# A change to a kernel

A Trainium2 kernel in Tile. Each change is traced through the code before it is run; then its result is given, and at the end why.

## The inputs

From the reference program:

~~~python
kernel_name = 'mk_xattn_ffn_d1_seqx_r8_18c863'
~~~

The reference program's inputs, by name, type and shape:

~~~text
x: float32 [8, 128, 512]
ctx_4096: float32 [8, 128, 512]
mask_1x1xSxS2_bk0: bool [1, 1, 128, 128]
L0_xattn_Wq: float32 [512, 4096]
L0_xattn_Wk: float32 [512, 1024]
L0_xattn_Wv: float32 [512, 1024]
L0_xattn_Wo: float32 [4096, 512]
L0_ffn_w1: float32 [1376, 512]
L0_ffn_w2: float32 [1376, 512]
L0_ffn_w3: float32 [512, 1376]
~~~

## The kernel

This version passes the check below.

~~~python
import math
from contextlib import ExitStack
import numpy as np
import concourse.bass as bass
import concourse.tile as tile
from concourse import mybir
from concourse.masks import make_identity
from concourse._compat import with_exitstack
F32 = mybir.dt.float32
F32R = mybir.dt.float32r
BF16 = mybir.dt.bfloat16
I32 = mybir.dt.int32
U8 = mybir.dt.uint8
AF = mybir.ActivationFunctionType
ALU = mybir.AluOpType
AX = mybir.AxisListType
P = 128
B, T, D = 8, 128, 512
NH, NKV, HD = 32, 8, 128
G = NH // NKV
H = 1376
KT = D // P
NHT = (H + P - 1) // P
EPS = 1e-5
ATTN_MULT = 0.08838834764831845
CAP = 30.0
BLK = 64
NF4 = np.array(
    [-1.0, -0.6961928009986877, -0.5250730514526367, -0.39491748809814453,
     -0.28444138169288635, -0.18477343022823334, -0.09105003625154495, 0.0,
     0.07958029955625534, 0.16093020141124725, 0.24611230194568634,
     0.33791524171829224, 0.44070982933044434, 0.5626170039176941,
     0.7229568362236023, 1.0], dtype=np.float32)
BOUNDS = (NF4[:-1] + NF4[1:]) * np.float32(0.5)
BIG = 2.0 ** 100
NEG = [i for i in range(15) if NF4[i] < 0]
POS = [i for i in range(15) if NF4[i + 1] > 0]
def tables():
    e = np.arange(0, HD, 2, dtype=np.float32)
    inv = (np.float32(1.0) / np.float32(10000.0) ** (e / np.float32(HD))).astype(np.float32)
    phase = np.arange(T, dtype=np.float32)[:, None] * inv[None, :]
    phase = np.tile(phase, (1, 2)).T
    cos, sin = np.cos(phase).astype(np.float32), np.sin(phase).astype(np.float32)
    sgn = sin.copy()
    sgn[:HD // 2] *= -1
    bias = np.array([np.nextafter(BOUNDS[i], np.float32(np.inf)) if i in NEG else -BOUNDS[i]
                     for i in range(15)] + [0], dtype=np.float32) * np.float32(BIG)
    return (np.ascontiguousarray(np.stack([cos, sgn])),
            np.ascontiguousarray(np.broadcast_to(bias, (P, 16))))
@with_exitstack
def block_kernel(ctx: ExitStack, tc: tile.TileContext, x, ctxt, mask, wq, wk, wv, wo, w1, w2, w3,
                 rope_tab, nf_bias, out):
    nc = tc.nc
    V, S, Q, E = nc.vector, nc.scalar, nc.gpsimd, nc.tensor
    cp = ctx.enter_context(tc.tile_pool(name="const", bufs=1))
    dram = ctx.enter_context(tc.tile_pool(name="dram", bufs=1, space=bass.MemoryType.DRAM))
    ps = ctx.enter_context(tc.tile_pool(name="ps", bufs=2, space=bass.MemoryType.PSUM))
    tp = ctx.enter_context(tc.tile_pool(name="tp", bufs=2))
    nf = ctx.enter_context(tc.tile_pool(name="nf", bufs=2))
    xp = ctx.enter_context(tc.tile_pool(name="xp", bufs=2))
    ctx.enter_context(tc.manual_schedule())
    def bank(tag, name):
        shape = [P, 1024 if tag == "pv" else 512]
        return ps.tile(shape, F32, tag=tag, name=name, bufs=2 if tag == "q" else 1)[:, :512]
    w12t_d = dram.tile([NHT, 2, P, 2, KT, P], F32, name="w12t_d")
    kr_d = dram.tile([NKV, 2, P, 512], F32, name="kr_d")
    v_d = dram.tile([NKV, P, B, HD], F32, name="v_d")
    dq3_d = dram.tile([P, 4 * H], F32, name="dq3_d")
    ident = cp.tile([P, P], F32, name="ident")
    make_identity(nc, ident)
    warm = bank("pv", "warm")
    for k in range(16):
        E.transpose(warm[:, k % 4 * P:(k % 4 + 1) * P], ident, ident)
    tab = cp.tile([P, 2, T], F32, name="tab")
    bias = cp.tile([P, 16], F32, name="bias")
    acc = [cp.tile([P, D], F32, name=f"acc{b}") for b in range(B)]
    def rsqrt(v, y, n, name):
        i = tp.tile([P, n], I32, tag="rs_i", name=f"i_{name}")
        t = tp.tile([P, n], F32, tag="rs_t", name=f"t_{name}")
        V.tensor_single_scalar(i, v.bitcast(I32), 1, op=ALU.logical_shift_right)
        V.tensor_scalar(y.bitcast(I32), i, -1.0, float(0x5F3759DF), ALU.mult, ALU.add)
        for _ in range(4):
            V.tensor_tensor(t, y, y, ALU.mult)
            V.scalar_tensor_tensor(t, t, -0.5, v, ALU.mult, ALU.mult)
            V.scalar_tensor_tensor(y, t, 1.5, y, ALU.add, ALU.mult)
    class LayerNorm:
        def __init__(self, bs, name):
            self.bs, self.name = list(bs), name
            self.mv = tp.tile([P, len(self.bs), 2], F32, tag="ln_mv", name=f"mv_{name}")
        def sums(self, b):
            st = tp.tile([P, 6], F32, tag="ln_st", name=f"st_{self.name}_{b}")
            V.bn_stats(st, acc[b])
            V.bn_aggr(self.mv[:, self.bs.index(b)], st)
        def finish(self):
            n = len(self.bs)
            self.y = tp.tile([P, n], F32, tag="ln_y", name=f"y_{self.name}")
            v = tp.tile([P, n], F32, tag="ln_v", name=f"v_{self.name}")
            V.tensor_single_scalar(v, self.mv[:, :, 1], EPS, op=ALU.add)
            rsqrt(v, self.y, n, self.name)
        def rows(self, b, tag="xn"):
            i = self.bs.index(b)
            xn = tp.tile([P, D], F32, tag=tag, name=f"xn_{self.name}_{b}")
            V.tensor_scalar(xn, acc[b], self.mv[:, i, 0:1], self.y[:, i:i + 1], ALU.subtract, ALU.mult)
            return xn
    def split(hi, lo, src, engine):
        S.copy(hi, src)
        engine.tensor_tensor(lo, src, hi, ALU.subtract)
    def transposed(hi, lo, src, name, tag):
        pt = bank(tag, f"pt_{name}")
        for k in range(KT):
            E.transpose(pt[:, k * P:(k + 1) * P], src[:, k * P:(k + 1) * P], ident)
        return lambda: split(hi, lo, pt.rearrange("p (k t) -> p k t", k=KT), V)
    def product(out, pairs):
        n = len(pairs)
        for i, ((ah, al), (bh, bl)) in enumerate(pairs):
            E.matmul(out, ah, bl, start=i == 0, stop=False)
            E.matmul(out, ah, bh, start=False, stop=False)
            E.matmul(out, al, bh, start=False, stop=i == n - 1)
    class Unit:
        def __init__(self, i):
            self.i, self.h, self.u = i, i if i < NHT else None, i - NHT
            self.n = 1024 if i < NHT else min(1024, 4 * H - self.u * 1024)
            self.nb = self.n // BLK
        def load(self):
            w = self.w = nf.tile([P, 1024], F32, tag="nf_w", name=f"w_{self.i}")[:, :self.n]
            if self.h is None:
                lo = self.u * 1024
                nc.sync.dma_start(w, w3.rearrange("(p e) h -> p (e h)", e=4)[:, lo:lo + self.n])
                return
            rows = slice(self.h * P, min(H, self.h * P + P))
            n = rows.stop - rows.start
            if n < P:
                Q.memset(w, 0.0)
            for j, src in enumerate((w1, w2)):
                nc.sync.dma_start(w[:n, j * D:(j + 1) * D], src[rows])
        def blocks(self, ap):
            return ap.rearrange("p (b k) -> p b k", k=BLK)
        def each(self, ap):
            return ap.unsqueeze(2).to_broadcast([P, self.nb, BLK])
        def scale(self):
            self.a = nf.tile([P, 16], F32, tag="nf_a", name=f"na_{self.i}")[:, :self.nb]
            r = self.r = nf.tile([P, 16], F32, tag="nf_r", name=f"nr_{self.i}")[:, :self.nb]
            V.tensor_reduce(self.a, self.blocks(self.w), AX.X, ALU.max, apply_absolute_value=True)
            V.tensor_single_scalar(r, self.a, 2.0 ** -126, op=ALU.max)
            V.reciprocal(r, r)
        def normalize(self):
            w = self.blocks(self.w)
            Q.tensor_tensor(w, w, self.each(self.r), ALU.mult)
        def bound(self, i):
            m = nf.tile([P, 1024], BF16, tag="nf_m", name=f"nm_{self.i}_{i}", bufs=3)[:, :self.n]
            up = i in POS
            S.activation(m, self.w, AF.Relu, bias=bias[:, i:i + 1], scale=BIG if up else -BIG)
            step = float(NF4[i + 1] - NF4[i])
            if i == NEG[-1]:
                self.c = ps.tile([P, 1024], F32, tag="c", name=f"nc_{self.i}", bufs=1)[:, :self.n]
                V.tensor_single_scalar(self.c, m, step, op=ALU.min)
            else:
                V.scalar_tensor_tensor(self.c, m, step, self.c, ALU.min,
                                       ALU.subtract if i == POS[0] else ALU.add)
        def finish(self):
            V.tensor_tensor(self.blocks(self.w), self.blocks(self.c), self.each(self.a), ALU.mult)
            if self.h is None:
                lo = self.u * 1024
                nc.sync.dma_start(dq3_d[:, lo:lo + self.n], self.w)
            else:
                to_store.extend(lambda tag, j=j: self.store(j, tag) for j in range(2))
        def store(self, j, tag):
            t = nf.tile([P, 2, KT, P], F32R, tag="nf_t", name=f"dqt_{self.h}_{j}")
            ready = transposed(t[:, 0], t[:, 1], self.w[:, j * D:(j + 1) * D], f"h{self.h}_{j}", tag)
            def later():
                ready()
                nc.sync.dma_start(w12t_d[self.h, j], t.bitcast(F32))
            stored.append(later)
    to_store, stored = [], []
    units = [Unit(i) for i in range(NHT + 6)]
    def quantize():
        for i, u in enumerate(units):
            for k, b in enumerate(NEG[::-1] + POS):
                u.bound(b)
                if i + 1 < len(units):
                    if k == 9 and i > 0:
                        units[i + 1].load()
                    if k == 12:
                        units[i + 1].scale()
                    if k == 13:
                        units[i + 1].normalize()
                if k == 14:
                    u.finish()
                yield
    stream = quantize()
    def pump(n):
        for _ in range(n):
            next(stream, None)
    def store(tag):
        if to_store:
            to_store.pop(0)(tag)
    def end_store():
        if stored:
            stored.pop()()
    def wide(name, pool=xp):
        return pool.tile([P, 2, KT, 512], F32R, tag="wide", name=name)
    wp = ctx.enter_context(tc.tile_pool(name="wp", bufs=2))
    a1 = ctx.enter_context(tc.tile_pool(name="a1", bufs=1))
    with ExitStack() as c1:
        xT = [wide(f"xT_{i}") for i in range(2)]
        cosq = a1.tile([P, T], F32, name="cosq")
        sgnq = a1.tile([P, T], F32, name="sgnq")
        mt = a1.tile([P, T], F32, name="mt")
        qr = {}
        raw_pool = []
        early = list(acc)
        def stage(src, shape, name):
            if early:
                raw = early.pop(0)
            else:
                raw = raw_pool[-1].tile([P, 512], F32, tag="raw", name=f"raw_{name}", bufs=3 if len(raw_pool) > 1 else 4)
            if len(shape) == 3:
                raw = raw.rearrange("p (k n) -> p k n", k=shape[1])
            nc.sync.dma_start(raw, src)
            return raw
        def columns(w, h, name):
            raw = stage(w[h], [P, KT, HD], name)
            t = wp.tile([P, 2, KT, HD], F32R, tag="wq", name=name, bufs=6)
            return t, lambda: split(t[:, 0], t[:, 1], raw, V if name == "wk_0" else Q)
        def rope(dst, src, cos, sgn, name, c=None):
            hd = HD // 2
            every = lambda ap: ap.unsqueeze(1).to_broadcast([P, 4, T])
            src4 = src.rearrange("p (b t) -> p b t", t=T)
            c = src4 if c is None else c
            s = tp.tile([P, 4, T], F32, tag="t2", name=f"rs_{name}")
            S.copy(s[:hd], src4[hd:])
            S.copy(s[hd:], src4[:hd])
            V.tensor_tensor(c, src4, every(cos), ALU.mult)
            Q.tensor_tensor(s, s, every(sgn), ALU.mult)
            return lambda: V.tensor_tensor(dst, c, s, ALU.add)
        wqt, todo = {}, {}
        def load_q(kv, g):
            wqt[kv, g], todo["q", kv, g] = columns(wq, kv * G + g, f"wq_{kv}_{g}")
        def q_proj(u, g):
            kv, half = divmod(u, 2)
            if g == 0:
                qr[u] = a1.tile([P, 4, G, T], F32, tag="qr", name=f"qr_{u}", bufs=2)
            pq = bank("q", f"pq_{u}_{g}")
            w, t = wqt[kv, g], xT[half]
            product(pq, [((w[:, 0, k], w[:, 1, k]), (t[:, 0, k], t[:, 1, k])) for k in range(KT)])
            return lambda: rope(qr[u][:, :, g, :], pq, cosq, sgnq, f"q{u}_{g}")
        with ExitStack() as c3:
            kv1 = c3.enter_context(tc.tile_pool(name="kv1", bufs=2))
            raw_pool.append(kv1)
            cT = [kv1.tile([P, KT, B * T], F32R, name=f"cT_{i}", bufs=1) for i in range(2)]
            wkt, wvt = {}, {}
            def load_c(half, k):
                cols = slice(half * 512, half * 512 + 512)
                raw = stage(ctxt[k * P:(k + 1) * P, cols], [P, 512], f"c_{half}_{k}")
                return lambda: split(cT[0][:, k, cols], cT[1][:, k, cols], raw, V)
            def load_v(j, k):
                raw = stage(wv[k * P:(k + 1) * P, j * 512:(j + 1) * 512], [P, 512], f"wv_{j}_{k}")
                if (j, k // 2) not in wvt:
                    wvt[j, k // 2] = kv1.tile([P, 2, 2, 512], F32R, tag="wv", name=f"wv_{j}_{k}", bufs=3)
                t = wvt[j, k // 2]
                return lambda: split(t[:, 0, k % 2], t[:, 1, k % 2], raw, (V, Q)[j])
            def load_k(kv, _):
                wkt[kv], later = columns(wk, kv, f"wk_{kv}")
                return later
            def load_first_q(g, _):
                load_q(0, g)
                return todo["q", 0, g]
            def k_proj(kv, half):
                cols = slice(half * 512, half * 512 + 512)
                pk = bank("q", f"pk_{kv}_{half}")
                w = wkt[kv]
                product(pk, [((w[:, 0, k], w[:, 1, k]), (cT[0][:, k, cols], cT[1][:, k, cols])) for k in range(KT)])
                def later():
                    kr = kv1.tile([P, 512], F32, tag="kr", name=f"kr_{kv}_{half}")
                    c = kv1.tile([P, 4, T], F32, tag="c", name=f"rc_k{kv}_{half}")
                    add = rope(kr.rearrange("p (b t) -> p b t", t=T), pk, tab[:, 0], tab[:, 1], f"k{kv}_{half}", c)
                    def last():
                        add()
                        nc.sync.dma_start(kr_d[kv, half], kr)
                    return last
                return later
            def v_proj(j, b):
                own = slice(b * T, b * T + T)
                pv = bank(("pv", "wo")[b % 2], f"pvp_{j}_{b}")
                product(pv, [((cT[0][:, k, own], cT[1][:, k, own]),
                              (wvt[j, k // 2][:, 0, k % 2], wvt[j, k // 2][:, 1, k % 2])) for k in range(KT)])
                def later():
                    v = kv1.tile([P, 4, HD], F32, tag="v", name=f"v_{j}_{b}")
                    S.copy(v, pv.rearrange("p (a d) -> p a d", a=4))
                    return lambda: nc.sync.dma_start(
                        v_d[4 * j:4 * j + 4, :, b, :].rearrange("a p d -> p a d"), v)
                return later
            mk8 = a1.tile([P, T], U8, name="mk8")
            def masks():
                mf = tp.tile([P, P], F32, tag="xn", name="mf")
                V.tensor_copy(mf, mk8)
                ones = tp.tile([P, P], F32, tag="xn", name="ones")
                Q.memset(ones, 1.0)
                pm = bank("s", "pm")
                E.transpose(pm[:, :T], mf, ident)
                V.tensor_copy(mt, pm[:, :T])
                pa = bank("s", "pa")
                E.matmul(pa[:, :T], ones, mt, start=True, stop=True)
                some = tp.tile([P, T], F32, tag="t_some", name="some", bufs=1)
                V.tensor_single_scalar(some, pa[:, :T], 1.0, op=ALU.min)
                V.tensor_tensor(cosq, tab[:, 0], some, ALU.mult)
                V.tensor_tensor(sgnq, tab[:, 1], some, ALU.mult)
                V.tensor_scalar(some, some, -1.0, 1.0, ALU.mult, ALU.add)
                V.tensor_tensor(mt, mt, some, ALU.max)
            def normal(b):
                own = slice(b % 4 * T, b % 4 * T + T)
                return transposed(xT[b // 4][:, 0, :, own], xT[b // 4][:, 1, :, own], xn.pop(b), f"x{b}", "s")
            def first():
                units[0].scale()
                units[0].normalize()
            tiles = [("k", 0, 0), ("k", 1, 0), ("k", 2, 0), ("k", 0, 1), ("k", 1, 1), ("k", 2, 1),
                     ("v", 0, 0), ("v", 0, 1), ("k", 3, 0), ("v", 0, 2), ("k", 3, 1), ("v", 0, 3),
                     ("k", 4, 0), ("v", 0, 4), ("k", 4, 1), ("v", 0, 5), ("k", 5, 0), ("v", 0, 6),
                     ("k", 5, 1), ("v", 0, 7), ("k", 6, 0), ("k", 6, 1), ("k", 7, 0), ("v", 1, 0),
                     ("v", 1, 1), ("k", 7, 1)] + [("v", 1, b) for b in range(2, B)] + [("q", 0, g) for g in range(G)]
            make = {"k": k_proj, "v": v_proj, "q": q_proj}
            plan = [[] for _ in range(len(tiles) + 1)]
            def load_tab(*_):
                nc.sync.dma_start(tab, rope_tab.rearrange("c d t -> d c t"))
                return lambda: None
            load = {"t": load_tab, "k": load_k, "c": load_c, "v": load_v, "q": load_first_q}
            loads = [(-1, "k", 0, 0)] + [(-1, "c", 0, k) for k in range(KT)]
            loads += [(-1, "t", 0, 0), (-1, "k", 1, 0), (0, "k", 2, 0), (0, "c", 1, 0), (0, "c", 1, 1), (1, "c", 1, 2), (1, "c", 1, 3)]
            loads += [(2, "v", 0, 0), (2, "v", 0, 1), (3, "v", 0, 2), (3, "v", 0, 3), (5, "k", 3, 0), (9, "k", 4, 0)]
            loads += [(12, "k", 5, 0), (15, "k", 6, 0), (17, "v", 1, 0), (18, "v", 1, 1), (19, "k", 7, 0)]
            loads += [(20, "v", 1, 2), (21, "v", 1, 3)] + [(24 + 2 * g, "q", g, 0) for g in range(G)]
            ready = []
            def advance(n):
                while True:
                    while loads and (early or len(ready) < 4) and loads[0][0] < n + 7:
                        when, what, i, j = loads.pop(0)
                        ready.append((when, load[what](i, j)))
                    if not ready or ready[0][0] > n:
                        return
                    ready.pop(0)[1]()
            plan[2] += [lambda: nc.sync.dma_start(bias, nf_bias), units[0].load]
            plan[3] += [lambda: nc.sync.dma_start(mk8, mask)]
            plan[5] += [units[1].load]
            for b in range(B):
                plan[2 + b].append(lambda b=b: nc.sync.dma_start(acc[b], x[b]))
            ln = LayerNorm(range(B), "x")
            xn, turned = {}, {}
            advance(-1)
            for b in range(B):
                plan[10 + b].append(lambda b=b: ln.sums(b))
                plan[18 + 2 * b].append(lambda b=b: xn.update({b: ln.rows(b)}))
                plan[19 + 2 * b].append(lambda b=b: turned.update({b: normal(b)}))
                plan[20 + 2 * b].append(lambda b=b: turned[b]())
            plan[6].append(first)
            plan[8].append(masks)
            plan[17].append(ln.finish)
            evac, last = None, None
            for n, (what, i, j) in enumerate(tiles):
                done = evac() if evac else None
                evac = make[what](i, j)
                if last:
                    last()
                last = done
                advance(n)
                end_store()
                for f in plan[n]:
                    f()
                if n % 2 == 0 and n >= 20:
                    store("s")
                if n >= 8 and n != 17:
                    pump(1)
            last()
            evac()()
            for f in plan[len(tiles)]:
                f()
        at = c1.enter_context(tc.tile_pool(name="at", bufs=2))
        raw_pool.append(at)
        wot, krt, vt, em, aT, ad = {}, {}, {}, {}, {}, {}
        def load_o(kv, g):
            h = kv * G + g
            raw = stage(wo[h * HD:(h + 1) * HD], [P, D], f"wo_{kv}_{g}")
            t = wot[kv, g] = at.tile([P, 2, D], F32R, tag="wo", name=f"wo_{kv}_{g}", bufs=8)
            todo["o", kv, g] = lambda: split(t[:, 0], t[:, 1], raw, Q if kv else V)
        def load_kv(kv):
            for half in range(2):
                krt[kv, half] = at.tile([P, 512], F32, tag="kr", name=f"krt_{kv}_{half}", bufs=4)
                nc.sync.dma_start(krt[kv, half], kr_d[kv, half])
            vt[kv] = at.tile([P, B, HD + 1], F32, tag="v", name=f"vt_{kv}")
            nc.sync.dma_start(vt[kv][:, :, :HD], v_d[kv])
            Q.memset(vt[kv][:, :, HD:], 1.0)
        def where(i):
            u, bb = divmod(i, 4)
            return u, u // 2, (u % 2) * 4 + bb, bb
        def scores(i):
            u, kv, b, bb = where(i)
            pl = bank("s", f"pl_{i}")
            E.matmul(pl, krt[kv, u % 2][:, bb * T:(bb + 1) * T], qr[u][:, bb].rearrange("p g t -> p (g t)"),
                     start=True, stop=True)
            th = at.tile([P, 512], F32, tag="th", name=f"th_{i}", bufs=3)
            S.activation(th, pl, AF.Tanh, scale=ATTN_MULT / CAP)
            S.activation(th, th, AF.Exp, scale=CAP)
            em[i] = th.rearrange("p (g t) -> p g t", g=G)
            Q.tensor_tensor(em[i], em[i], mt.unsqueeze(1).to_broadcast([P, G, T]), ALU.mult)
        def values(i):
            u, kv, b, bb = where(i)
            ad[i] = at.tile([P, G, HD], F32, tag="ad", name=f"ad_{i}")
            pv = ps.tile([P, G, 256], F32, tag="pv", name=f"pv_{i}", bufs=1)
            for g in range(G):
                E.matmul(pv[:, g, :HD + 1], em[i][:, g], vt[kv][:, b], start=True, stop=True)
            rs = tp.tile([P, G], F32, tag="rs", name=f"rs_{i}")
            V.reciprocal(rs.unsqueeze(2), pv[:, :, HD:HD + 1])
            V.tensor_tensor(ad[i], pv[:, :, :HD], rs.unsqueeze(2).to_broadcast([P, G, HD]), ALU.mult)
        def turn(i):
            aT[i] = at.tile([P, 2, G, T], F32R, tag="aT", name=f"aT_{i}")
            transposed(aT[i][:, 0], aT[i][:, 1], ad[i].rearrange("p g d -> p (g d)"), f"a{i}", "q")()
        def project(i):
            u, kv, b, bb = where(i)
            po = bank("wo", f"po_{i}")
            product(po, [((aT[i][:, 0, g], aT[i][:, 1, g]), (wot[kv, g][:, 0], wot[kv, g][:, 1]))
                         for g in range(G)])
            V.tensor_tensor(acc[b], acc[b], po, ALU.add)
        load_kv(0)
        early.append(tp.tile([P, 512], F32, tag="xn", name="raw_wo_0"))
        for g in range(G):
            load_o(0, g)
        end_store()
        N = 2 * NKV * 4
        xT2 = {}
        def normal2(b, xn, tag):
            if b % 4 == 0:
                xT2[b // 4] = wide(f"xT2_{b // 4}")
            t = xT2[b // 4]
            own = slice(b % 4 * T, b % 4 * T + T)
            return transposed(t[:, 0, :, own], t[:, 1, :, own], xn, f"y{b}", tag)
        w12, hT = {}, {}
        def load_w12(h):
            w12[h] = [wp.tile([P, 2, KT, P], F32R, tag="wq", name=f"w12_{h}_{j}", bufs=6) for j in range(2)]
            for j in range(2):
                nc.gpsimd.dma_start(w12[h][j], w12t_d[h, j])
        def gate_up(half, h, pool=None, between=None):
            t = xT2[half]
            pg, pu = bank("q", f"pg_{half}_{h}"), bank(("pv", "wo")[(half + h) % 2], f"pu_{half}_{h}")
            def one(w, p):
                product(p, [((w[:, 0, k], w[:, 1, k]), (t[:, 0, k], t[:, 1, k])) for k in range(KT)])
            one(w12[h][0], pg)
            if between:
                between()
            one(w12[h][1], pu)
            if h % 4 == 0:
                shape, name = [P, min(4, NHT - h), 512], f"hT_{half}_{h}"
                if h == 0:
                    hT[half, 0] = a1.tile(shape, F32, tag="qr", name=name, bufs=2)
                else:
                    hT[half, h // 4] = pool.tile(shape, F32, tag="hT", name=name, bufs=4)
            def later():
                sg = tp.tile([P, 512], F32, tag="t1", name=f"sg_{half}_{h}")
                S.activation(sg, pg, AF.Silu)
                V.tensor_tensor(hT[half, h // 4][:, h % 4], sg, pu, ALU.mult)
            return later
        due = {0: [("o", 0, 0)], 1: [("o", 0, 1), ("o", 0, 2), ("o", 0, 3)]}
        for i in range(N):
            u, kv, b, bb = where(i)
            s8 = i % 8
            if kv + 1 < NKV:
                if s8 == 0:
                    load_kv(kv + 1)
                if s8 < 4:
                    load_q(kv + 1, s8)
                else:
                    load_o(kv + 1, s8 - 4)
                due.setdefault(i + (2 if i < 4 else 1), []).append(("q" if s8 < 4 else "o", kv + 1, s8 % 4))
            if 0 <= i - 3:
                project(i - 3)
            if i == 59:
                ln = LayerNorm(range(4), "y0")
            if 59 <= i < 63:
                ln.sums(i - 59)
            store("s")
            if 0 <= i - 2 and i > 2:
                turn(i - 2)
            end_store()
            if i < 63:
                pump(1)
            turned = [q_proj(u + 1, g)() for g in ({0: (0, 1), 1: (2,), 2: (3,), 3: ()}.get(i, (bb,)))
                      if u + 1 < 2 * NKV]
            if i == 2:
                turn(0)
            if 0 <= i - 1:
                values(i - 1)
            scores(i)
            for f in turned:
                f()
            pump(2 if 1 < i < 58 else 1 if i < 62 else 0)
            if i == 62:
                ln.finish()
                xn = {k: ln.rows(k, ("xn", "t2")[k // 2]) for k in range(4)}
            if i == 63:
                for k in range(4):
                    normal2(k, xn[k], "q")()
            for k in due.pop(i, ()):
                todo[k]()
            if i == 61:
                for h in range(3):
                    load_w12(h)
        project(N - 3)
        turn(N - 2)
        values(N - 1)
        ln = LayerNorm((4, 5), "y1")
        ln.sums(4)
        ln.sums(5)
        project(N - 2)
        turn(N - 1)
        ln.finish()
        xn = {k: ln.rows(k) for k in (4, 5)}
        ln = LayerNorm((6, 7), "y2")
        ln.sums(6)
        evac = gate_up(0, 0, between=lambda: project(N - 1))
        ln.sums(7)
        ln.finish()
        xn.update({k: ln.rows(k, "t2") for k in (6, 7)})
        turned = [normal2(k, xn[k], ("s", "wo")[k % 2]) for k in (4, 5)]
        evac()
        for f in turned:
            f()
        evac = gate_up(0, 1)
    f1 = ctx.enter_context(tc.tile_pool(name="f1", bufs=2))
    w3t, d3, hs, turned = {}, {}, {}, {}
    def load_w3(h):
        n = min(P, H - h * P)
        d3[h] = f1.tile([P, 4, P], F32, tag="o", name=f"d3_{h}", bufs=4)[:, :, :n]
        nc.sync.dma_start(d3[h], dq3_d.rearrange("p (e h) -> p e h", e=4)[:, :, h * P:h * P + n])
    def turn_w3(h):
        n = min(P, H - h * P)
        pool, tag, bufs = (f1, "w3t", 8) if h < 8 else (nf, "nf_t", 2) if h < 10 else (nf, "nf_w", 2)
        t = w3t[h] = pool.tile([P, 2, KT, P], F32R, tag=tag, name=f"w3t_{h}", bufs=bufs)
        if h % 3 == 0:
            turned[0] = ps.tile([P, 1024], F32, tag="c", name=f"pt3_{h}", bufs=1)
        pt = bank("s", f"pt3_{h}") if h % 3 == 2 else turned[0][:, h % 3 * 512:h % 3 * 512 + 512]
        for e in range(4):
            E.transpose(pt[:n, e * P:(e + 1) * P], d3[h][:, e], ident)
        own = t.rearrange("p i k c -> p i (k c)")[:n].rearrange("p i (c e) -> p i c e", e=4)
        split(own[:, 0], own[:, 1], pt[:n].rearrange("p (e c) -> p c e", e=4), V)
    def split_h(b, i):
        n = min(4, NHT - 4 * i)
        t = hs[b, i] = wp.tile([P, 2, KT, P], F32R, tag="wq", name=f"hs_{b}_{i}", bufs=6)
        split(t[:, 0, :n], t[:, 1, :n], hT[b // 4, i][:, :, b % 4 * T:b % 4 * T + T], V)
    order = [(0, 2), (1, 0), (1, 1), (1, 2)] + [(half, h) for h in range(3, NHT) for half in range(2)]
    down = [(b, i) for b in range(B) for i in range(3)]
    last = len(order) - 1
    w3_at = {last - 3: (0, 1, 2), last - 2: (3, 4, 5), last - 1: (6, 7, 8), last: (9, 10)}
    for n, (half, h) in enumerate(order):
        evac()
        evac = gate_up(half, h, f1)
        if n == 0:
            for f in [normal2(k, xn[k], ("s", "wo")[k % 2]) for k in (6, 7)]:
                f()
        if half == 1 and h + 3 < NHT:
            load_w12(h + 3)
        pump(0 if n < 1 else 4 if n % 4 == 1 else 3 if n < last - 4 else 10 ** 6)
        if n == last:
            for b, i in down[:3]:
                split_h(b, i)
        for k in w3_at.get(n, ()):
            turn_w3(k)
        for k in w3_at.get(n + 1, ()):
            load_w3(k)
    evac()
    for n, (b, i) in enumerate(down):
        if n + 3 < len(down):
            split_h(*down[n + 3])
        if i == 0:
            pairs = []
        for h in range(4 * i, min(NHT, 4 * i + 4)):
            m = min(P, H - h * P)
            t, s = w3t[h].rearrange("p i k c -> p i (k c)"), hs[b, i]
            pairs.append(((s[:m, 0, h % 4], s[:m, 1, h % 4]), (t[:m, 0], t[:m, 1])))
        if i == 2:
            o = f1.tile([P, D], F32, tag="o", name=f"o_{b}", bufs=4)
            parts = 2 if b == B - 1 else 1
            for j in range(parts):
                own = slice(j * D // parts, (j + 1) * D // parts)
                pd = bank("q", f"pd_{b}_{j}")
                product(pd[:, own], [(s, (th[:, own], tl[:, own])) for s, (th, tl) in pairs])
                V.tensor_tensor(o[:, own], acc[b][:, own], pd[:, own], ALU.add)
                nc.sync.dma_start(out[b][:, own], o[:, own])
_INS = ["x", "ctx_4096", "mask_1x1xSxS2_bk0", "L0_xattn_Wq", "L0_xattn_Wk", "L0_xattn_Wv",
        "L0_xattn_Wo", "L0_ffn_w1", "L0_ffn_w2", "L0_ffn_w3"]
def laid_out(name, a):
    if a.dtype == np.bool_:
        return a.reshape(a.shape[-2:])
    if name == "ctx_4096":
        return np.ascontiguousarray(a.reshape(B * T, D).T)
    if name in ("L0_xattn_Wq", "L0_xattn_Wk"):
        return np.ascontiguousarray(a.reshape(KT, P, -1, HD).transpose(2, 1, 0, 3))
    return a
def kernel(**inputs):
    import concourse.bacc as bacc
    from concourse.bass_utils import run_bass_kernel_spmd
    nc = bacc.Bacc("TRN2", target_bir_lowering=False, num_devices=1)
    arrays, args = {}, []
    for name in _INS:
        arrays[f"in_{name}"] = laid_out(name, np.ascontiguousarray(inputs[name]))
    arrays["in_rope"], arrays["in_bias"] = tables()
    for name, a in arrays.items():
        args.append(nc.dram_tensor(name, a.shape, mybir.dt.from_np(a.dtype), kind="ExternalInput").ap())
    args.append(nc.dram_tensor("out", (B, T, D), F32, kind="ExternalOutput").ap())
    with tile.TileContext(nc) as tc:
        block_kernel(tc, *args)
    r = run_bass_kernel_spmd(nc, [arrays], core_ids=[0])
    return r.results[0]["out"]
~~~

## The check

Each version is built for the chip and then run in the instruction-level simulator with its race detector on. The run must end, and the outputs must be finite and agree with the reference within bounds. A version can fail by a data race, a semaphore race, a deadlock, NaN or inf, wrong values, a read of memory that it has not written, or a refusal by the build. The simulator fills memory that was never written with NaN and refuses most reads of bytes that still belong to an earlier tile. Tile gives a tile its slot at its first write; tiles of one tag take their slots in the order in which the code first writes them, while other ready work may be reordered; a deadlock over slots is found when the kernel is built.

## Change 1, to the kernel above

~~~diff
--- before.py
+++ after.py
@@ -163,7 +163,7 @@
                 lo = self.u * 1024
                 nc.sync.dma_start(dq3_d[:, lo:lo + self.n], self.w)
             else:
-                to_store.extend(lambda tag, j=j: self.store(j, tag) for j in range(2))
+                fresh.extend(lambda tag, j=j: self.store(j, tag) for j in range(2))
         def store(self, j, tag):
             t = nf.tile([P, 2, KT, P], F32R, tag="nf_t", name=f"dqt_{self.h}_{j}")
             ready = transposed(t[:, 0], t[:, 1], self.w[:, j * D:(j + 1) * D], f"h{self.h}_{j}", tag)
@@ -171,7 +171,7 @@
                 ready()
                 nc.sync.dma_start(w12t_d[self.h, j], t.bitcast(F32))
             stored.append(later)
-    to_store, stored = [], []
+    fresh, to_store, stored = [], [], []
     units = [Unit(i) for i in range(NHT + 6)]
     def quantize():
         for i, u in enumerate(units):
@@ -194,6 +194,8 @@
     def store(tag):
         if to_store:
             to_store.pop(0)(tag)
+        to_store.extend(fresh)
+        fresh.clear()
     def end_store():
         if stored:
             stored.pop()()
@@ -243,7 +245,10 @@
             pq = bank("q", f"pq_{u}_{g}")
             w, t = wqt[kv, g], xT[half]
             product(pq, [((w[:, 0, k], w[:, 1, k]), (t[:, 0, k], t[:, 1, k])) for k in range(KT)])
-            return lambda: rope(qr[u][:, :, g, :], pq, cosq, sgnq, f"q{u}_{g}")
+            def later():
+                c = None if u > 1 else raw_pool[-1].tile([P, 4, T], F32, tag="c", name=f"rc_q{u}_{g}", bufs=2 - u)
+                return rope(qr[u][:, :, g, :], pq, cosq, sgnq, f"q{u}_{g}", c)
+            return later
         with ExitStack() as c3:
             kv1 = c3.enter_context(tc.tile_pool(name="kv1", bufs=2))
             raw_pool.append(kv1)
@@ -432,14 +437,15 @@
             t = xT2[b // 4]
             own = slice(b % 4 * T, b % 4 * T + T)
             return transposed(t[:, 0, :, own], t[:, 1, :, own], xn, f"y{b}", tag)
-        w12, hT = {}, {}
+        w12, hT, ups = {}, {}, []
         def load_w12(h):
             w12[h] = [wp.tile([P, 2, KT, P], F32R, tag="wq", name=f"w12_{h}_{j}", bufs=6) for j in range(2)]
             for j in range(2):
                 nc.gpsimd.dma_start(w12[h][j], w12t_d[h, j])
         def gate_up(half, h, pool=None, between=None):
             t = xT2[half]
-            pg, pu = bank("q", f"pg_{half}_{h}"), bank(("pv", "wo")[(half + h) % 2], f"pu_{half}_{h}")
+            pg, pu = bank("q", f"pg_{half}_{h}"), bank(("pv", "wo")[len(ups) % 2], f"pu_{half}_{h}")
+            ups.append(h)
             def one(w, p):
                 product(p, [((w[:, 0, k], w[:, 1, k]), (t[:, 0, k], t[:, 1, k])) for k in range(KT)])
             one(w12[h][0], pg)
@@ -518,7 +524,7 @@
         ln.sums(7)
         ln.finish()
         xn.update({k: ln.rows(k, "t2") for k in (6, 7)})
-        turned = [normal2(k, xn[k], ("s", "wo")[k % 2]) for k in (4, 5)]
+        turned = [normal2(k, xn[k], ("s", "q")[k % 2]) for k in (4, 5)]
         evac()
         for f in turned:
             f()
@@ -552,7 +558,7 @@
         evac()
         evac = gate_up(half, h, f1)
         if n == 0:
-            for f in [normal2(k, xn[k], ("s", "wo")[k % 2]) for k in (6, 7)]:
+            for f in [normal2(k, xn[k], ("s", "q")[k % 2]) for k in (6, 7)]:
                 f()
         if half == 1 and h + 3 < NHT:
             load_w12(h + 3)
~~~

### Trace

1. The hunks, in order.
   - `Unit.finish` appends its two closures to `fresh` instead of `to_store`.
   - The list `fresh` is created.
   - `store` moves `fresh` into `to_store` after its own pop. Tags concerned: `nf_w`, `nf_t`, and bank tag `s`.
   - `q_proj` returns a `later` that, for u of 0 or 1, gives `rope` an SBUF tile of tag `c`, `[P, 4, T]` F32 (2048 B), from `raw_pool[-1]` with `bufs=2 - u`. Before, `c` was the PSUM source itself.
   - `gate_up` picks `pv` or `wo` by `len(ups) % 2` rather than `(half + h) % 2`.
   - `normal2` for rows 5 and 7 takes bank tag `q` instead of `wo`.

2. Does the added delay in `store` let a weight slot be reloaded before its transposes are written? `nf_w` has two slots, and `units[i + 1].load()` at k == 9 takes the slot of unit i-1. Unit m-1 finishes at pump 15m, and the load that needs its slot comes at pump 15m+10.
   - First trip: pumps start at n = 8 and skip n = 17. Pump 15 is at n = 23 and pump 25 at n = 33. `store` runs at 24 (moves), 26 (j = 0) and 28 (j = 1), before 33.
   - The tile loop holds 36 tiles and 27 pumps. Attention trips 0 and 1 add two pumps each, so trip i from 2 to 58 starts at pump 3i+26.
   - Second unit: pump 30 is in trip 1, after its `store`. Trip 2 moves, trip 3 pops j = 0, trip 4 pops j = 1 and `end_store` finishes it. Pump 40 is the third pump of trip 4, so it comes later.
   - A middle or late unit: 15m = 3i+27, so the finish is the second pump of trip i and the reload is the third pump of trip i+3. The pops fall in trips i+2 and i+3, before that pump. For m = 11, i = 46 and the last pop is in trip 49, ahead of `load_w12` at 61.

   The source order keeps every release ahead of its reuse, by a narrow margin.

3. Does the alternation in `gate_up` put two live results on one bank? `ups` is 0 for (0, 0), giving `pv`; (0, 1) gets `wo`; (0, 2) `pv`; (1, 0) `wo`. `evac()` precedes every later `gate_up`, so each `pu` has been read before the next is allocated. `project(N - 1)` inside the first one uses `wo`, while `pu` is on `pv`. No conflict.

4. Rows 5 and 7 on `q`: the tag has two slots. At rows 4 and 5, `pg_0_0` holds one slot and `pt_y5` takes the other; `turn(N-1)` has already emptied its own. `evac()` and the split follow before `gate_up(0, 1)` asks for `q`. At n == 0, `pg_0_2` holds one and `pt_y7` the other, with `pg_0_1` evacuated above. Two slots suffice.

5. The new `c` operand: `V.tensor_tensor(c, src4, every(cos), ALU.mult)` reads PSUM once and writes fp32 SBUF, which is legal. The ScalarE copies still read `src4`, now never overwritten. The add reads SBUF `c` and `s`, both written in `rope` first. The values equal the old product.

6. For u = 0 the pool is `kv1` and `bufs` is 2, the same count as `rc_k`. In the tile loop `done = evac()` writes tile n-1's `c`, then `last()` runs the add of n-2. At most two are live. This place holds.

7. Space in `at`: one extra 2048 B. `at` becomes raw 6144 + wo 32768 + kr 8192 + v 8256 + th 6144 + ad 4096 + aT 8192 + c 2048 = 75840. The others are const 17984, tp about 13300, nf 22784, xp 32768, wp 24576, a1 18048. The total is about 205300 B against about 208 KiB = 212992 B, which the Trainium skill's SBUF page gives as usable. It fits with more than 5 KiB to spare.

8. For u = 1, `raw_pool[-1]` is `at`, since `raw_pool.append(at)` precedes the attention loop, and `bufs` is 1. How many are live? At i = 0, `u + 1` is 1 and the dictionary gives `(0, 1)`:
   `turned = [q_proj(u + 1, g)() for g in (0, 1)]`.
   The calls trace, in order: product q1_0; rope writes `rc_q1_0`; product q1_1; rope writes `rc_q1_1`. Only afterwards, past `scores(i)`, does `for f in turned: f()` trace the add that reads `rc_q1_0`.

9. Both tiles are therefore live, with one slot. The first write of `rc_q1_1` is a VectorE instruction needing the release of `rc_q1_0`. That release needs the add `V.tensor_tensor(dst, c, s, ALU.add)` of g = 0, which is also on VectorE and behind that write in source order. If VectorE's instructions are kept in source order, an add behind the blocked write cannot run.

10. Could the scheduler lift the add ahead? `ctx.enter_context(tc.manual_schedule())` names an order set by the code. The body of that mode is not printed. The kernel's other counts fit source order exactly: two `t2` tiles and two `q` banks for this pair at i = 0, and the hand-placed stores of step 2. Nothing here asks for the add to move. Trips 1 and 2 ask for one `c` each, so the pair at i = 0 is the only excess.

11. Weighing: the store delay, bank choices, operands and space close. The one place that does not is tag `c` in `at`, where two tiles are held at once in a single slot and the release is traced behind the second tile's first write. Under the code's order that is a circular wait, which would be found while the kernel is built, before any values exist. The residual doubt is whether the mode lets the add go first. The forecast is a slot deadlock.

Verdict before the run: it deadlocks (chance of passing: 14 in 100).

### Result

The version deadlocked.

~~~text
DeadlockException: Deadlock detected!
Tile rc_q1_1_1275 (needed by I-1279, InstTensorTensor from kernel.py::235) is waiting for a slot of tag 'c' of pool 'at' (bufs=1); all of that tag's slots are held by rc_q1_0_1256.
Tile rs_q1_2_1316 (needed by I-1317, InstTensorCopy from kernel.py::233) is waiting for a slot of tag 't2' of pool 'tp' (bufs=2); all of that tag's slots are held by rs_q1_0_1257, rs_q1_1_1276.
Tile pq_1_3_1353 (needed by I-1354, InstMatmult from kernel.py::116) is waiting for a slot of tag 'q' of pool 'ps' (bufs=2); all of that tag's slots are held by pq_1_1_1262, pq_1_2_1302.
Tile raw_wq_1_0_1231 (needed by I-1232, InstDMACopy from kernel.py::221) is waiting for a slot of tag 'raw' of pool 'at' (bufs=3); all of that tag's slots are held by raw_wo_0_1_1215, raw_wo_0_2_1218, raw_wo_0_3_1221.
If the tiles on a line above must be live at the same time, raise bufs= for their tag or give some of them another tag.
  line 613, in kernel: with tile.TileContext(nc) as tc:
~~~

## Trying a fix

Steps 8 and 9 found it: `rc_q1_1_1275` waits on tag `c` of pool `at` (bufs=1), held by `rc_q1_0_1256`. The `t2`, `q` and `raw` waits follow. The fault is `bufs=2 - u`; a repair needs two slots for the pair at trip 0.

~~~diff
--- before.py
+++ after.py
@@ -247,5 +247,5 @@
             product(pq, [((w[:, 0, k], w[:, 1, k]), (t[:, 0, k], t[:, 1, k])) for k in range(KT)])
             def later():
-                c = None if u > 1 else raw_pool[-1].tile([P, 4, T], F32, tag="c", name=f"rc_q{u}_{g}", bufs=2 - u)
+                c = None if u > 1 else raw_pool[-1].tile([P, 4, T], F32, tag="c", name=f"rc_q{u}_{g}", bufs=2)
                 return rope(qr[u][:, :, g, :], pq, cosq, sgnq, f"q{u}_{g}", c)
             return later
~~~

Two slots hold `rc_q1_0` and `rc_q1_1` until their adds; trips 1 and 2 hold one tile each. The second slot costs 2048 B: `at` becomes 77888 B, only 64 B above `kv1`'s 77824 B, which already fits beside the same outer pools. The total is about 207360 B of about 208 KiB. The delayed stores and the moved banks were never reached by a run and could hide a fault, but their recounted order closes. A pass is likely. Chance of passing: 90 in 100.

The patched version passed the check.

The pass confirms the second slot, and the patch cures the fault. It adds no order and gives up only the `2 - u` count, so the change stays, at a cost of 2048 B more in `at`. Two slots are not the only repair, as the try has it: by the slot rule, one slot would also serve if the add of g = 0 came before the first write of `rc_q1_1`, but no run tried that. The store delay and the bank choices passed only together with the rest; no run tested them alone. The patched version was not run on a chip.

## Why change 1 failed

The rule that decides comes from the message and the check's slot rule, with the order of the code on VectorE: a tile gets its slot at its first write, tiles of one tag in the order of the code, and keeps it until its last use has run, so with one slot it deadlocks when that last use is ordered behind the next tile's first write, as the add of g = 0 is here. Before change 1, `c` was the PSUM source itself, `pq`, in one of the two `q` banks, so the pair fitted without a slot of its own.

On a chip. The build stops while the instructions are being ordered, so no program exists and nothing reaches a chip.

The trace in hindsight. The forecast was right, and steps 8 and 9 decided it.

Step 10 rested partly on a guess, because the body of `tc.manual_schedule()` is not printed. The result settles the doubt that step 11 kept: the add was not moved ahead.

Step 2's pump counts and step 7's byte sums recount correctly. Step 7 left out `kv1`, which at 77824 bytes exceeds the 75840 of `at`. Change 1 adds nothing to `kv1`, since `rc_k` already had two `c` slots there.

The patched version passed with the hunks of steps 2 to 4 unaltered, which supports their closure in the simulator.

To carry over. When a change gives a helper's result its own tile and the helper returns the last reader as a closure, count at every call site how many such closures are pending at once, and compare that with the `bufs` of the tile's tag in the pool that the call takes it from. Here `raw_pool[-1]` names a different pool at different call sites. More pending closures than slots is a deadlock when the pending reader is ordered behind the next tile's first write.
